# A change to a kernel

A Trainium2 kernel in Tile. Each change is traced through the code before it is run; then its result is given, and at the end why.

## The inputs

From the reference program:

~~~python
kernel_name = 'mk_prb_d1_jaxref_r8_fd708a'
_drawn_inputs = setup_inputs
def setup_inputs(seed: int=0):
    np.random.seed(seed)
    _w = jnp.asarray
    def _L0_attn_setup():
        import jax, jax.numpy as jnp
        import numpy as np
        N_HEADS = 16
        LOCAL_WINDOW = 64
        ROPE_BASE = 10000.0
        def _rotate_half(x):
            x1 = x[..., 0::2]
            x2 = x[..., 1::2]
            return jnp.stack((-x2, x1), axis=-1).reshape(x.shape)
        def _rope_cache(T, hd, dtype):
            half = hd // 2
            inv_freq = 1.0 / ROPE_BASE ** (jnp.arange(half, dtype=dtype) / half)
            t = jnp.arange(T, dtype=dtype)
            freqs = t[:, None] * inv_freq[None, :]
            cos = jnp.repeat(jnp.cos(freqs), 2, axis=-1)
            sin = jnp.repeat(jnp.sin(freqs), 2, axis=-1)
            return (cos, sin)
        key = jax.random.key(seed)
        k1, k2, k3, k4 = jax.random.split(key, 4)
        B, T, C = (2, 256, 128)
        x = jax.random.normal(k1, (B, T, C), dtype=jnp.float32)
        Wqkv = jax.random.normal(k2, (3 * C, C), dtype=jnp.float32) * 0.02
        Wproj = jax.random.normal(k3, (C, C), dtype=jnp.float32) * 0.02
        bproj = jax.random.normal(k4, (C,), dtype=jnp.float32) * 0.02
        return {'x': x, 'Wqkv': Wqkv, 'Wproj': Wproj, 'bproj': bproj}
    _L0_attn_in = _L0_attn_setup()
    def _L0_ffn_setup():
        import jax, jax.numpy as jnp
        import numpy as np
        NUM_EXPERTS = 8
        TOP_K = 2
        D = 128
        H = 4 * D
        B, S = (4, 256)
        key = jax.random.key(seed)
        ks = jax.random.split(key, 8)
        s = 0.02
        return {'x': jax.random.normal(ks[0], (B, S, D), dtype=jnp.float32), 'gate_w': jax.random.normal(ks[1], (NUM_EXPERTS, D), dtype=jnp.float32) * s, 'gate_b': jnp.zeros((NUM_EXPERTS,), dtype=jnp.float32), 'w1': jax.random.normal(ks[2], (NUM_EXPERTS, D, H), dtype=jnp.float32) * s, 'b1': jnp.zeros((NUM_EXPERTS, H), dtype=jnp.float32), 'w2': jax.random.normal(ks[3], (NUM_EXPERTS, H, D), dtype=jnp.float32) * s, 'b2': jnp.zeros((NUM_EXPERTS, D), dtype=jnp.float32)}
    _L0_ffn_in = _L0_ffn_setup()
    _d = {'L0_attn_x': _L0_attn_in['x'], 'L0_attn_Wqkv': _L0_attn_in['Wqkv'], 'L0_attn_Wproj': _L0_attn_in['Wproj'], 'L0_attn_bproj': _L0_attn_in['bproj'], 'L0_ffn_gate_w': _L0_ffn_in['gate_w'], 'L0_ffn_gate_b': _L0_ffn_in['gate_b'], 'L0_ffn_w1': _L0_ffn_in['w1'], 'L0_ffn_b1': _L0_ffn_in['b1'], 'L0_ffn_w2': _L0_ffn_in['w2'], 'L0_ffn_b2': _L0_ffn_in['b2']}
    _x0 = _d['L0_attn_x']
    _d['L0_attn_x'] = jax.random.normal(jax.random.fold_in(jax.random.key(seed), 1), (32, 256, 128), dtype=_x0.dtype)
    del _x0
    return _d
def setup_inputs(seed=0):
    import zlib
    import numpy as np
    out = dict(_drawn_inputs(seed))
    spreads = {'L0_ffn_gate_b': (0.0, 0.1), 'L0_ffn_b1': (0.0, 0.48), 'L0_ffn_b2': (0.0, 0.1)}
    factors = {'L0_attn_Wqkv': 6.39, 'L0_attn_Wproj': 6.27, 'L0_attn_bproj': 2.773}
    for name, (base, spread) in spreads.items():
        noise = np.random.default_rng([zlib.crc32(name.encode()), seed]).standard_normal(out[name].shape)
        drawn = base * np.exp(spread * noise) if base else spread * noise
        out[name] = jnp.asarray(drawn.astype(out[name].dtype))
    for name, factor in factors.items():
        out[name] = (out[name] * factor).astype(out[name].dtype)
    return out
~~~

## The kernel

This version passes the check below. Parts that the changes do not touch are left out, as marked.

~~~python
import math
from contextlib import ExitStack
import numpy as np
import concourse.bass as bass
import concourse.tile as tile
from concourse import mybir
from concourse.masks import make_identity
from concourse._compat import with_exitstack
F32 = mybir.dt.float32
I32 = mybir.dt.int32
BF16 = mybir.dt.bfloat16
AF = mybir.ActivationFunctionType
ALU = mybir.AluOpType
AX = mybir.AxisListType
PSUM = bass.MemoryType.PSUM
P = 128
NH = 16
HD = 8
WIN = 64
T = 256
NE = 8
EPS = 1e-5
ROPE_BASE = 10000.0
NEG = -1.0e30
TB = 512
NT = TB // P
BT = 256
NF, NHB, NHU = 57, 21, 14
NB = NF + NHB
HT = BT // 2
ER = 8192 + HT
NI = NHB - NHU
NG = 4
HB = 64
NR = HB + 12
C_COS = 0
C_SIN = 256
C_HEAD = 512
C_MQ = 516
C_MK = 772
C_PICK = 964
C_PRE = 1220
C_TIE = 1348
C_NUM = 1356
C_BASE = 1364
C_RUN = C_BASE + NE
C_BLK = C_RUN + 17 * NE
C_AT = C_BLK + NB
C_ROW = C_AT + NB
C_VOID = C_ROW + 128
C_ALL = C_VOID + 15
ROW = 130
def constants():
    f = np.float32
    c = np.zeros((P, C_ALL), f)
    p = np.arange(P)
    e = np.arange(NE)
    c[:, C_PRE : C_PRE + P] = p[:, None] < p[None, :]
    c[:, C_TIE : C_TIE + NE] = NE - e
    c[:, C_HEAD : C_HEAD + 4] = (p % 4)[:, None] == np.arange(4)[None, :]
    c[:, C_NUM : C_NUM + NE] = e
    n = np.arange(NB)
    c[:, C_BLK : C_BLK + NB] = np.where(n < NF, n, n - NF)
    c[:, C_AT : C_AT + NB] = np.where(n < NF, BT * n, HT * (n - NF - NHU) + NE * ER)
    c[:, C_ROW : C_ROW + 128] = p[:, None] + P * np.arange(128)[None, :]
    c[:, C_BASE : C_BASE + NE] = ER * e
    c[:, C_RUN : C_RUN + 17 * NE] = np.arange(17 * NE) % 17 > 0
    c[:, C_VOID : C_VOID + 15] = 2 * 8192 + HT * np.arange(15)[None, :] + p[:, None]
    r = (p % HB)[:, None]
    k = np.arange(2 * HB)[None, :]
    ok = (k >= r) & (k <= r + WIN)
    c[:, C_MQ : C_MQ + 2 * HB] = np.where(ok & (k >= HB), f(0), f(NEG))
    c[:, C_MQ + 2 * HB : C_MQ + 4 * HB] = np.where(ok, f(0), f(NEG))
    q = np.arange(HB)[None, :]
    c[:, C_MK : C_MK + HB] = np.where(q >= r, f(0), f(NEG))
    c[:, C_MK + HB : C_MK + 2 * HB] = np.where(q <= r, f(0), f(NEG))
    c[:, C_MK + 2 * HB : C_MK + 3 * HB] = NEG
    for i in range(4):
        at = C_PICK + HB * i
        c[:HB, at : at + HB] = np.eye(HB, dtype=f)
        c[HB + 3 * i : HB + 3 * i + 3, at : at + HB] = 1
    half = HD // 2
    inv = f(1.0) / f(ROPE_BASE) ** (np.arange(half, dtype=f) / f(half))
    freq = np.arange(T, dtype=f)[None, :] * inv[p % 32 // 8][:, None]
    c[:, C_COS : C_COS + T] = np.cos(freq)
    c[:, C_SIN : C_SIN + T] = np.sin(freq) * np.where(p % 8 < 4, f(-1), f(1))[:, None]
    return c, np.zeros((P, 2 * P), f)
@with_exitstack
def tile_layer(
# ... lines 90 to 100 left out
    b2: bass.AP,
    cst: bass.AP,
    zero: bass.AP,
    out: bass.AP,
):
    nc = tc.nc
    B, _, D = x.shape
    H = w1.shape[2]
    NHC = H // P
    NU = B * T // TB
    NN = NU * NT
    GN = NN // NG
    WROW = H + NHC * D + D
    xf = x.rearrange("b t d -> (b t) d")
    of = out.rearrange("b t d -> (b t) d")
    keep = ctx.enter_context(tc.tile_pool(name="keep", bufs=1))
    def kept(name, shape, dtype=F32):
        return keep.tile(shape, dtype, tag=name, name=name)
    EN = mybir.EngineType
# ... lines 120 to 123 left out
    def pool(name, bufs, **kw):
        return pools.enter_context(tc.tile_pool(name=name, bufs=bufs, **kw))
    fixed, work = pool("fixed", 1), pool("work", 2)
# ... lines 127 to 129 left out
    xnp = early.enter_context(tc.tile_pool(name="xnp", bufs=1))
    small = early.enter_context(tc.tile_pool(name="small", bufs=2))
    xns = [xnp.tile([P, NT, ROW], F32, tag=f"xn{u}", name=f"xn{u}") for u in range(NU)]
    raw = ExitStack()
    rawp = raw.enter_context(tc.tile_pool(name="raw", bufs=1))
    ident = kept("ident", [P, P])
    make_identity(nc, ident)
    c = kept("c", [P, C_ALL])
    wqkv_n = rawp.tile([P, 3, D], F32, tag="wqkv_n", name="wqkv_n")
    gw_n = rawp.tile([NE, D], F32, tag="gw_n", name="gw_n")
    wproj_n = rawp.tile([P, D], F32, tag="wproj_n", name="wproj_n")
    gb = kept("gb", [P, NE])
    b1_n = kept("b1_n", [NE, H])
    b2_n = rawp.tile([NE, D], F32, tag="b2_n", name="b2_n")
    bp_n = rawp.tile([NE, D], F32, tag="bp_n", name="bp_n")
# ... lines 145 to 147 left out
    nc.scalar.dma_start(out=b2_n, in_=b2)
    xs = [kept(f"x{u}", [P, NT, D]) for u in range(NU)]
    def load_x(u, tiles=slice(0, NT)):
        at = u * TB
        nc.sync.dma_start(
            out=xs[u][:, tiles, :],
            in_=xf[at + tiles.start * P : at + tiles.stop * P, :].rearrange(
                "(n p) d -> p n d", p=P
            ),
        )
    load_x(0, slice(0, 2))
    nc.sync.dma_start(out=wqkv_n, in_=wqkv.rearrange("(t p) c -> p t c", p=P))
    nc.sync.dma_start(out=c[:, 0:C_MQ], in_=cst[:, 0:C_MQ])
    load_x(0, slice(2, 4))
    nc.sync.dma_start(out=c[:, C_MQ:C_PICK], in_=cst[:, C_MQ:C_PICK])
    load_x(1)
    nc.sync.dma_start(out=c[:, C_PICK:C_ALL], in_=cst[:, C_PICK:C_ALL])
    nc.sync.dma_start(out=wproj_n, in_=wproj)
    def loads_late():
        for u in range(2, NU):
            yield False
            load_x(u)
            if u == 2:
                nc.sync.dma_start(out=b1_n, in_=b1)
    xs_d = tc.dram_tile([NE * ER + NI * HT, ROW], F32, name="xs_d")
    ys_d = tc.dram_tile([2 * B * T + (NE + NI) * HT, D], F32, name="ys_d")
    w_d = tc.dram_tile([NE, P, WROW], F32, name="w_d")
    b2_d = tc.dram_tile([NE, D], F32, name="b2_d")
    cos = c[:, C_COS : C_COS + T].unsqueeze(1).to_broadcast([P, 2, T])
    sin = c[:, C_SIN : C_SIN + T].unsqueeze(1).to_broadcast([P, 2, T])
    wT = kept("wT", [P, 3, D])
    gwT = kept("gwT", [P, NE])
    wpT = kept("wpT", [P, D])
    nhalf = kept("nhalf", [P, NT])
    w_all = kept("w_all", [P, NN, NE])
    goes = kept("goes", [P, 2, NN, 2], I32)
    slot = kept("slot", [P, NN, 2], I32)
    run = kept("run", [P, NE, GN + 1])
    ends = kept("ends", [1, NE], I32)
    exps = kept("exps", [1, 2, NB], I32)
    b1_b = kept("b1_b", [P, NHC, NB])
    ones = kept("ones", [P, P])
    xnT = [kept(f"xnT{u}", [P, TB]) for u in range(NU)]
    def weights(misc):
        pw = misc("pw")
        for t in range(3):
            nc.tensor.transpose(pw[:, t * D : (t + 1) * D], wqkv_n[:, t, :], ident)
        for t in (1, 0):
            natural = pw[:, t * D : (t + 1) * D].rearrange(
                "p (i s d) -> p i d s", i=4, s=4
            )
            nc.vector.tensor_copy(
                wT[:, t, :].rearrange("p (i d s) -> p i d s", i=4, d=HD), natural
            )
        nc.vector.tensor_copy(wT[:, 2, :], pw[:, 2 * D : 3 * D])
    def weights_gates(misc):
        pw2 = misc("pw2")
        nc.tensor.matmul(pw2[:, 0:NE], lhsT=gw_n, rhs=ident[0:NE, 0:NE], start=True, stop=True)
        nc.vector.tensor_copy(gwT, pw2[:, 0:NE])
    def weights_late(misc):
        pw3 = misc("pw3")
        nc.tensor.transpose(pw3[:, 0:D], wproj_n, ident)
        nc.vector.tensor_copy(wpT, pw3[:, 0:D])
        nc.vector.tensor_add(b2_n, b2_n, bp_n)
        nc.sync.dma_start(out=b2_d[:, :], in_=b2_n)
    mq = kept("mq", [P, 2, 2 * HB], BF16)
    unit = kept("unit", [P, P], BF16)
    unit2 = kept("unit2", [P, HB], BF16)
    pick_i = kept("pick_i", [NR, 4, HB], BF16)
    own, nxt, non = (slice(C_MK + HB * n, C_MK + HB * (n + 1)) for n in range(3))
    def masks():
        nc.vector.tensor_copy(
            mq, c[:, C_MQ : C_MQ + 4 * HB].rearrange("p (n k) -> p n k", n=2)
        )
        nc.vector.tensor_copy(unit2[0:HB, :], ident[0:HB, 0:HB])
        nc.vector.tensor_copy(unit2[HB:P, :], ident[HB:P, HB:P])
    def masks_late():
        nc.vector.tensor_copy(unit, ident)
        nc.vector.tensor_copy(
            pick_i, c[0:NR, C_PICK : C_PICK + 4 * HB].rearrange("p (i k) -> p i k", i=4)
        )
    def norm(u, lo=0, hi=NT):
        tiles, nt, name = slice(lo, hi), hi - lo, f"{u}_{lo}"
        st = small.tile([P, NT, 6], F32, tag="st", name=f"st{name}")
        mv = small.tile([P, NT, 2], F32, tag="mv", name=f"mv{name}")
        for n in range(nt):
            if n % 2 == 0:
                yield True
            nc.vector.bn_stats(st[:, n, :], xs[u][:, lo + n, :])
            nc.vector.bn_aggr(mv[:, n, :], st[:, n, :])
        ve = small.tile([P, NT], F32, tag="ve", name=f"ve{name}")
        nc.vector.tensor_scalar_add(ve[:, 0:nt], mv[:, 0:nt, 1], EPS)
        rstd = small.tile([P, NT], F32, tag="rstd", name=f"rstd{name}")
        att.then(
            lambda: nc.gpsimd.tensor_tensor(rstd[:, 0:nt], ve[:, 0:nt], nhalf[:, 0:nt], ALU.pow)
        )
        yield False
        off = small.tile([P, NT], F32, tag="off", name=f"off{name}")
        nc.vector.scalar_tensor_tensor(
            off[:, 0:nt], mv[:, 0:nt, 0], -1.0, rstd[:, 0:nt], ALU.mult, ALU.mult
        )
        xn = xns[u]
        for n in range(nt):
            nc.scalar.activation(
                xn[:, lo + n, 0:D], xs[u][:, lo + n, :], AF.Identity,
                bias=off[:, n : n + 1], scale=rstd[:, n : n + 1],
            )
        yield False
        pt = misc(f"pt{name}")
        for n in range(nt):
            nc.tensor.transpose(pt[:, n * P : (n + 1) * P], xn[:, lo + n, 0:D], ident)
        nc.scalar.copy(xnT[u][:, lo * P : hi * P], pt[:, 0 : nt * P])
        yield False
        pg = misc(f"pg{name}")
        for n in range(nt):
            nc.tensor.matmul(
                pg[:, n * NE : (n + 1) * NE], lhsT=xnT[u][:, (lo + n) * P : (lo + n + 1) * P],
                rhs=gwT, start=True, stop=True,
            )
        nc.vector.tensor_add(
            w_all[:, u * NT + lo : u * NT + hi, :],
            pg[:, 0 : nt * NE].rearrange("p (n e) -> p n e", e=NE),
            gb.unsqueeze(1).to_broadcast([P, nt, NE]),
        )
    def route(g, rt, misc):
        tiles = slice(g * GN, (g + 1) * GN)
        def temp(name, shape, dtype=F32):
            return rt.tile(shape, dtype, tag=name, name=f"{name}_{g}")
        def wide(a):
            return a.unsqueeze(2).to_broadcast([P, GN, NE])
# ... lines 278 to 297 left out
        both = temp("both", [P, GN, NE])
# ... lines 299 to 308 left out
        row = temp("row", [P, GN, NE])
# ... lines 310 to 334 left out
    def blocks(rt, misc):
        yield False
        def temp(name, shape, dtype=F32):
            return rt.tile(shape, dtype, tag=name, name=name)
        after, base = run[:, :, GN], c[:, C_BASE : C_BASE + NE]
        def steps_of(name, more, size):
            n_i = temp(f"{name}_i", [P, NE], I32)
            nc.vector.scalar_tensor_tensor(n_i, after, float(more), base, ALU.add, ALU.subtract)
            nc.vector.tensor_single_scalar(
                n_i, n_i, size.bit_length() - 1, ALU.arith_shift_right
            )
            n = temp(name, [P, NE])
            nc.vector.tensor_copy(n, n_i)
            return n
# ... lines 349 to 351 left out
        def bounds(n, count):
            nc.vector.tensor_tensor_scan(
                f[:, n + 1, :], ones[:, 0:NE], count, 0.0, ALU.mult, ALU.add
            )
            nc.vector.tensor_sub(f[:, n, :], f[:, n + 1, :], count)
# ... lines 357 to 414 left out
    def numbers(u, k):
        nc.gpsimd.tensor_copy(
            xns[u][:, :, D:].bitcast(I32), goes[:, k, u * NT : (u + 1) * NT, :]
        )
    def spread_tile(n, k):
        spread.append(
            nc.gpsimd.indirect_dma_start(
                out=xs_d,
                out_offset=bass.IndirectOffsetOnAxis(ap=slot[:, n, k : k + 1], axis=0),
                in_=xns[n // NT][:, n % NT, :],
                in_offset=None,
            )
        )
    def apart(transfers, name):
        transfers = [t.ins for t in transfers]
        for t in transfers:
            tc.add_to_no_dep_group(name, t)
        for t in transfers:
            tc.declare_no_dep(t, group=name, reason="rows of their own")
    class Attention:
        def __init__(self, us, pools):
            self.us = us
            self.work, self.ps_m, self.ps_y, self.ps_s, fixed = pools
            self.fixed = fixed
            self.vsts, self.kms, self.qms, self.rss = [], [], [], []
            self.qk, self.half = {}, {}
            self.seqs = {}
            self.ended = set()
            self.added = set()
            self.warmed = []
            self.later = []
            self.past = []
        def then(self, work):
            self.later.append(work)
        def flush(self):
            for work in self.later:
                work()
            self.later.clear()
        def clear(self, n):
            fixed = self.fixed
            def put(a, value):
                if n == 0:
                    nc.gpsimd.memset(a, value)
                else:
                    some = ident[:, 0:1].to_broadcast(a.shape)
                    nc.scalar.activation(a, some, AF.Identity, bias=value, scale=0.0)
            vst = fixed.tile([P, 3, 4, 2, 32], F32, tag=f"vst{n}", name=f"vst{n}")
            put(vst.rearrange("p n i o k -> p (n i o k)"), 1.0)
            self.vsts.append(vst)
            if n > 0:
                km = fixed.tile([P, 4, HB + T], F32, tag=f"km{n}", name=f"km{n}")
                put(km.rearrange("p s t -> p (s t)"), 0.0)
                self.kms.append(km)
            qm = fixed.tile([P, 4, T], F32, tag=f"qm{n}", name=f"qm{n}")
            put(qm.rearrange("p s t -> p (s t)"), 0.0)
            self.qms.append(qm)
        def masks(self, n):
            yield False
            fixed = self.fixed
            pair = []
            self.rss.append(pair)
            for o, kinds in enumerate(((own, nxt, own, nxt), (non, own, nxt, own))):
                rs = fixed.tile([NR, 4, T], BF16, tag=f"rs{n}{o}", name=f"rs{n}{o}")
                for j, kind in enumerate(kinds):
                    nc.scalar.copy(
                        rs[0:HB, :, j * HB : (j + 1) * HB],
                        c[0:HB, kind].unsqueeze(1).to_broadcast([HB, 4, HB]),
                    )
                pair.append(rs)
                yield False
        def misc(self, name, dtype=F32):
            return self.ps_m.tile(
                [P, 2048 // mybir.dt.size(dtype)], dtype, tag="misc", name=name
            )
        def project(self, u, t, halves=slice(0, 2), alone=False):
            name = f"{'qk'[t]}{u}_{halves.start}"
            a = self.misc(f"p{name}")
            to = slice(halves.start * T, halves.stop * T)
            nc.tensor.matmul(a[:, to], lhsT=wT[:, t, :], rhs=xnT[u][:, to], start=True, stop=True)
            if (u, t) not in self.half:
                self.half[u, t] = [
                    self.work.tile(
                        [P, 2, T], F32, tag=("qT", "kT")[t], name=f"r{name}", bufs=2 + t
                    ),
                    self.work.tile([P, 2, T], F32, tag="rot", name=f"rot{name}"),
                ]
            ra, rb = (x[:, halves, :] for x in self.half[u, t])
            nc.vector.stream_shuffle(
                rb.rearrange("p b t -> p (b t)"), a[:, to], [n ^ 4 for n in range(32)]
            )
            if alone:
                nc.vector.tensor_mul(rb, rb, sin[:, halves, :])
            else:
                self.then(lambda: nc.gpsimd.tensor_mul(rb, rb, sin[:, halves, :]))
            nc.vector.tensor_mul(
                ra, a[:, to].rearrange("p (b t) -> p b t", t=T), cos[:, halves, :]
            )
        def sum(self, u, t, halves=slice(0, 2)):
            ra, rb = self.half[u, t]
            nc.vector.tensor_add(ra[:, halves, :], ra[:, halves, :], rb[:, halves, :])
            self.qk[u, t] = ra
        def alone(self, z, t, queues=(nc.sync,)):
            a = self.qk[z // 2, t][:, z % 2, :]
            to = (self.qms, self.kms)[t][z % 3]
            at = HB * t
            for s in range(4):
                queues[s % len(queues)].dma_start(
                    out=to[s::4, s, at : at + T], in_=a[s::4, :]
                )
        def alone_first(self):
            a = self.qk[0, 1][:, 0, :]
            for s in range(4):
                nc.scalar.activation(
                    self.kms[0][:, s, HB:], a, AF.Identity,
                    scale=c[:, C_HEAD + s : C_HEAD + s + 1],
                )
        def warm(self, n, tag="sl"):
            ps = self.ps_s.tile([P, 2, 4, P], F32, tag=tag, name=f"warm{len(self.warmed)}")
            self.warmed.append(n)
            some = ident.bitcast(BF16)
            for k in range(n):
                nc.tensor.matmul(
                    ps[:, k % 2, :, :], lhsT=some[:, 0:P],
                    rhs=some[:, 0:P].unsqueeze(1).to_broadcast([P, 4, P]),
                    start=True, stop=True, skip_group_check=True,
                )
        def v(self, z):
            u, t0 = z // 2, z % 2 * T
            pv = self.misc(f"pv{z}")
            for n in range(2):
# ... lines 545 to 548 left out
                )
            for rows, tiles, frm in (
                (slice(0, P), slice(0, 2), slice(0, 2)),
                (slice(0, HB), slice(2, 3), slice(1, 2)),
                (slice(HB, P), slice(2, 3), slice(0, 1)),
            ):
                flat = self.vsts[z % 3][rows, tiles].rearrange("p n i o k -> p (n i o k)")
                step = flat.ap[-1][0]
                n = tiles.stop - tiles.start
                nc.scalar.copy(
                    bass.AP(
                        tensor=flat.tensor, offset=flat.offset,
                        ap=[flat.ap[0], [64 * step, 4 * n], [48 * step, 2], [step, 16]],
                    ),
                    pv[rows, frm.start * P : frm.stop * P].rearrange(
                        "p (i o k) -> p i o k", o=2, k=16
                    ),
                )
        def high(self, z, m, ip):
            q, km = self.qk[z // 2, 0][:, z % 2, :], self.kms[z % 3]
            ps = self.ps_s.tile([P, 2, 4, P], F32, tag="sh", name=f"sh{z}_{m}{ip}")
            def masks():
                for ii in range(2):
                    half = slice(HB * ii, HB * ii + HB)
                    for h in range(2):
                        which = 0 if m == 0 and h == 0 else 1
                        nc.tensor.matmul(
                            ps[HB * h : HB * h + HB, ii, :, :],
                            lhsT=unit2[half, :],
                            rhs=mq[half, which, :].unsqueeze(1).to_broadcast([HB, 4, 2 * HB]),
                            start=True, stop=False, skip_group_check=True,
                        )
            def scores():
                for h in range(2):
                    t = 2 * m + h
                    for ii in range(2):
                        r = slice(32 * (2 * ip + ii), 32 * (2 * ip + ii) + 32)
                        nc.tensor.matmul(
                            ps[HB * h : HB * h + HB, ii, :, :],
                            lhsT=q[r, t * HB : (t + 1) * HB],
                            rhs=km[r, :, t * HB : (t + 2) * HB],
                            start=False, stop=True, skip_group_check=True,
                        )
                        yield
            def drain():
                if (m, ip) == (0, 0):
                    self.seqs[z] = dict(
                        mx=self.work.tile([P, 2, 4, 4], F32, tag="mx", name=f"mx{z}")
                    )
                mx = self.seqs[z]["mx"][:, m, 2 * ip : 2 * ip + 2, :]
                nc.vector.tensor_reduce(mx, ps, AX.X, ALU.max, negate=True)
                self.past.append(mx[0:1, 0, 0:1])
            return masks, scores, drain
        def parts(self, z):
            mx = self.seqs[z]["mx"]
            pc = self.work.tile([P, 2, 4, 4, 3], BF16, tag="pc", name=f"pc{z}")
            at = [pc[:, :, :, :, n].rearrange("p m s i -> p m i s") for n in range(3)]
            rest = self.work.tile([P, 2, 4, 4], F32, tag="rest", name=f"rest{z}")
            nc.vector.tensor_copy(at[0], mx)
            nc.vector.tensor_sub(rest, mx, at[0])
            nc.vector.tensor_copy(at[1], rest)
            nc.vector.tensor_sub(at[2], rest, at[1])
            self.seqs[z]["pc"] = pc
            self.past.append(pc[0:1, 0, 0, 0, 2:3])
        def parts_rows(self, z, both=False):
            pc = self.seqs[z]["pc"]
            pm = self.misc(f"pm{z}", BF16)
            for s in range(4):
                for m in range(2):
                    nc.tensor.transpose(
                        pm[HB:NR, s * T + m * P : s * T + m * P + P],
                        pc[:, m, s, :, :].rearrange("p i n -> p (i n)"), unit,
                    )
            for n, rs in enumerate(self.rss[z % 2]):
                (nc.vector.tensor_copy if both and n else nc.scalar.copy)(
                    rs[HB:NR, :, :], pm[HB:NR, :].rearrange("p (s t) -> p s t", s=4)
                )
        def less(self, z, n, ip, tag="sl"):
            k, qm, rs = self.qk[z // 2, 1][:, z % 2, :], self.qms[z % 3], self.rss[z % 2]
            ps = self.ps_s.tile([P, 2, 4, P], F32, tag=tag, name=f"sl{z}_{n}{ip}")
            def masks():
                for ii in range(2):
                    for e in range(2):
                        nc.tensor.matmul(
                            ps[HB * e : HB * e + HB, ii, :, :],
                            lhsT=pick_i[:, 2 * ip + ii, :],
                            rhs=rs[e][:, :, n * P : (n + 1) * P],
                            start=True, stop=False, skip_group_check=True,
                        )
            def scores():
                does = ((0, 0, 0, P), (1, 1, HB, P)) if n == 0 else (
                    (0, 2, 0, P), (1, 1, 0, HB), (1, 3, HB, P))
                for e, kt, lo, hi in does:
                    for ii in range(2):
                        r = slice(32 * (2 * ip + ii), 32 * (2 * ip + ii) + 32)
                        nc.tensor.matmul(
                            ps[HB * e : HB * e + HB, ii, :, lo:hi],
                            lhsT=k[r, kt * HB : (kt + 1) * HB],
                            rhs=qm[r, :, n * P + lo : n * P + hi],
                            start=False, stop=True, skip_group_check=True,
                        )
                        yield
            def drain():
                pr = self.work.tile([P, 2, 4, P], F32, tag="pr", name=f"pr{z}_{n}{ip}", bufs=3)
                nc.scalar.activation(pr, ps, AF.Exp, scale=1.0 / math.sqrt(HD))
                self.seqs[z]["pr", n, ip] = pr
            return masks, scores, drain
        def values(self, z, n):
            q = self.seqs[z]
            py = self.ps_y.tile([P, 4, P], F32, tag="y", name=f"y{z}_{n}")
            for tile_, lo, hi in ((0, 0, P),) if n == 0 else ((2, 0, HB), (1, HB, P)):
                for o in range(2):
                    for i in range(4):
                        nc.tensor.matmul(
                            py[32 * i : 32 * i + 32, 2 * o : 2 * o + 2, lo:hi],
                            lhsT=self.vsts[z % 3][:, tile_, i, o, :],
                            rhs=q["pr", n, i // 2][:, i % 2, 2 * o : 2 * o + 2, lo:hi],
                            start=True, stop=True, skip_group_check=True,
                        )
            if n == 0:
                q["yt"] = self.work.tile([P, 4, 8, 32], F32, tag="yt", name=f"yt{z}", bufs=1)
# ... lines 670 to 674 left out
        def divide(self, z):
            flat = self.seqs[z]["yt"].rearrange("p s n k -> p (s n k)")
            step = flat.ap[-1][0]
            def view(at, ap):
                return bass.AP(
                    tensor=flat.tensor, offset=flat.offset + at * step,
                    ap=[flat.ap[0]] + [[x * step, y] for x, y in ap],
                )
            rc = self.work.tile([P, 4, 8], F32, tag="rc", name=f"rc{z}")
            nc.vector.reciprocal(rc, view(30, [(248, 4), (32, 8)]))
            yn = self.work.tile([P, 8, 4, HD], F32, tag="yn", name=f"yn{z}", bufs=1)
# ... lines 686 to 690 left out
            yT = self.work.tile([P, T], F32, tag="yT", name=f"yT{z}")
# ... lines 692 to 708 left out
        def out(self, z):
            u, b = z // 2, z % 2
            nc.sync.dma_start(
                out=of[z * T : (z + 1) * T, :].rearrange("(n p) d -> p n d", p=P),
                in_=xs[u][:, 2 * b : 2 * b + 2, :],
            )
# ... lines 715 to 717 left out
            def live(y):
                return first <= y < stop
            def together(*works):
                works = [w for w in works if w is not None]
                for w in works:
                    w[0]()
                going = [w[1]() for w in works]
                while going:
                    going = [g for g in going if next(g, going) is not going]
                for w in reversed(works):
                    w[2]()
            def turn(z, r):
                self.now = z, r
                next(beside, None)
                self.flush()
                self.past.clear()
# ... lines 734 to 783 left out
    att = Attention(list(range(NU)), (work, ps_m, ps_y, ps_s, fixed))
    misc = att.misc
    nc.gpsimd.memset(nhalf, -0.5)
    att.kms.append(fixed.tile([P, 4, HB + T], F32, tag="km0", name="km0"))
# ... lines 788 to 791 left out
    for h in range(2):
        for _ in range(2):
            next(first[h])
        att.flush()
    next(first[0])
    weights(misc)
    att.warm(3)
    next(first[0])
    next(first[1])
    att.warm(2)
    masks()
    att.clear(0)
    att.project(0, 1, sides[0], alone=True)
    att.sum(0, 1, sides[0])
    next(first[1])
    att.alone_first()
    att.project(0, 0, sides[0], alone=True)
    att.sum(0, 0, sides[0])
    att.project(0, 1, sides[1])
    att.flush()
    second = norm(1)
    def opening():
        att.sum(0, 1, sides[1])
        att.project(0, 0, sides[1])
        att.clear(1)
        nc.gpsimd.memset(ones, 1.0)
        for _ in range(3):
            next(second)
        yield
        att.sum(0, 0, sides[1])
        weights_gates(misc)
        for _ in range(2):
            next(second)
        for g in first:
            for _ in g:
                pass
        yield
        masks_late()
        for _ in att.masks(0):
            pass
        att.clear(2)
        weights_late(misc)
        nc.gpsimd.tensor_copy(
            goes[:, :, :, 0], c[:, C_ROW : C_ROW + 2 * NN].rearrange("p (k n) -> p k n", k=2)
        )
        raw.close()
        yield
    def experts():
        with (
            tc.tile_pool(name="wt", bufs=5) as wt,
            tc.tile_pool(name="hid", bufs=2) as hid,
            tc.tile_pool(name="io", bufs=2) as io,
        ):
            def load(b):
                e = nc.sync.value_load(exps[0:1, 0, b : b + 1], min_val=0, max_val=NE - 1)
                n = 2 if b < NF else 1
                end = NE * ER - HT if b < NF else NE * ER + NI * HT
                r = nc.sync.value_load(
                    exps[0:1, 1, b : b + 1], min_val=0, max_val=end - n * P
                )
                x = wt.tile([P, 2, ROW], F32, tag="xg", name=f"xg{b}")[:, 0:n]
                nc.sync.dma_start(
                    out=x, in_=xs_d[bass.ds(r, n * P), :].rearrange("(p n) d -> p n d", n=n)
                )
                w = wt.tile([P, WROW], F32, tag="w", name=f"w{b}")
# ... lines 857 to 860 left out
            def turn(b, x):
                n = x.shape[1]
                pt = misc(f"pxg{b}")[:, 0 : n * P]
                for j in range(n):
                    nc.tensor.transpose(pt[:, j * P : (j + 1) * P], x[:, j, 0:D], ident)
                xT = io.tile([P, BT], F32, tag="xT", name=f"xgT{b}")[:, 0 : n * P]
                nc.vector.tensor_copy(xT, pt)
                at = io.tile([P, 2, 2], I32, tag="at", name=f"at{b}", bufs=4)[:, 0:n]
                nc.vector.tensor_copy(at, x[:, :, D:].bitcast(I32))
                return xT, at
            def up(b, xT, w):
                t = xT.shape[1]
                h = hid.tile([P, NHC, BT], F32, tag="h", name=f"h{b}")[:, :, 0:t]
                for k, tag in ((0, "sh"), (2, "sl")):
                    ph = ps_s.tile([P, 2, 4, P], F32, tag=tag, name=f"ph{b}_{k}").rearrange(
# ... lines 876 to 889 left out
            def down(b, h, w, at):
                m = at.shape[1]
                z = w[:, H : H + NHC * D].rearrange("p (k d) -> p k d", d=D)
                po = ps_y.tile([P, 4, P], F32, tag="y", name=f"po{b}").rearrange(
# ... lines 894 to 901 left out
                y = io.tile([P, 2, D], F32, tag="y", name=f"yg{b}", bufs=4)[:, 0:m]
# ... lines 903 to 942 left out
    def collect(fin):
        def rows(u):
            y = fin.tile([P, 2, NT, D], F32, tag="yc", name=f"yc{u}", bufs=3)
            for k in range(2):
                at = k * B * T + u * TB
                nc.sync.dma_start(
                    out=y[:, k], in_=ys_d[at : at + TB, :].rearrange("(n p) d -> p n d", p=P)
                )
            return y
        ahead = [rows(u) for u in range(3)]
        for _ in range(3):
# ... lines 954 to 965 left out
    def beside():
        yield from opening()
        rt = early.enter_context(tc.tile_pool(name="rt", bufs=1))
        void = rt.tile([P, NE, ROW], F32, tag="void", name="void")
        nc.gpsimd.memset(void, 0.0)
        def fill(first, n):
            at = C_VOID + first
            nc.gpsimd.tensor_copy(void[:, 0:n, D].bitcast(I32), c[:, at : at + n])
        def pack():
            for e in range(NE):
                yield False
                nc.sync.dma_start(out=w_d[e, :, 0:H], in_=w1[e])
                nc.sync.dma_start(
                    out=w_d[e, :, H : H + NHC * D].rearrange("p (k d) -> p k d", d=D),
                    in_=w2[e].rearrange("(k p) d -> p k d", p=P),
                )
                yield False
                nc.sync.dma_start(
                    out=w_d[e, :, H + NHC * D :], in_=b2_d[e : e + 1, :].to_broadcast([P, D])
                )
# ... lines 986 to 1000 left out
        def scatters():
            for g in range(NG):
                while g not in slots:
                    yield
                for n in range(2 * GN):
                    k, tile_ = n // GN, g * GN + n % GN
                    if n % NT == 0:
                        numbers(tile_ // NT, k)
                    nc.gpsimd.tensor_copy(gap, att.past[0] if n % 2 == 0 else att.past[-1])
                    spread_tile(tile_, k)
                    if n % 2:
                        yield
        going = [["norm1", second, False]]
        finished = {"norm0"}
        def begin(name, steps, urgent=False):
            entry = [name, steps, next(steps)]
            going.insert(0, entry) if urgent else going.append(entry)
        def go_on(entry):
            entry[2] = next(entry[1], None)
            if entry[2] is None:
                finished.add(entry[0])
                going.remove(entry)
        rows = NE * ER
        fill(NE, NI)
        spread.append(
            nc.sync.dma_start(
                out=xs_d[rows : rows + NI * HT, :].rearrange("(j p) d -> p j d", p=P),
                in_=void[:, 0:NI],
            )
        )
        transfers = scatters()
        u, g, last = 2, 0, False
        while next(transfers, transfers) is not transfers:
            z, r = att.now
            if (z, r) == (0, 3):
                begin("loads", loads_late())
            if (z, r) == (1, 1):
                begin("masks1", att.masks(1))
            if (z, r) == (3, 0):
                begin("pack", pack())
            room = ((2, 2, 0, 0) if z == 0 else (1, 1, 0, 1) if z % 2 else (2, 1, 0, 1))[r]
            light = [e for e in going if e[2] is False]
            for entry in light:
                go_on(entry)
            while room > 0:
                due = [e for e in going if e[2] is True and e not in light]
                if due:
                    go_on(due[0])
                elif u < NU:
                    begin(f"norm{u}", norm(u))
                    u += 1
                    continue
                else:
                    break
                room -= 1
            if g < NG and all(f"norm{n}" in finished for n in range(NU // NG * (g + 1))):
                begin(f"route{g}", route(g, rt, misc), urgent=True)
                g += 1
            slots.extend(n for n in range(NG) if f"route{n}" in finished and n not in slots)
            if len(slots) == NG and not last:
                begin("blocks", blocks(rt, misc))
                last = True
            if "blocks" in finished and "fills" not in [e[0] for e in going] + list(finished):
# ... lines 1064 to 1070 left out
        yield from collect(late.enter_context(tc.tile_pool(name="fin", bufs=1)))
# ... lines 1072 to 1074 left out
_INS = [
# ... lines 1076 to 1078 left out
_OUTS = [((32, 256, 128), "float32")]
def kernel(**inputs):
# ... lines 1081 to 1087 left out
    for name, a in given.items():
        arrays[f"in_{name}_dram"] = a
        args.append(
            nc.dram_tensor(
# ... lines 1092 to 1094 left out
    for i, (shape, dtype) in enumerate(_OUTS):
        dt = mybir.dt.from_np(np.dtype(dtype))
        args.append(nc.dram_tensor(f"out_{i}_dram", shape, dt, kind="ExternalOutput").ap())
# ... lines 1098 to 1102 left out
~~~

## The check

Each version is built for the chip and then run in the instruction-level simulator with its race detector on. The run must end, and the outputs must be finite and agree with the reference within bounds. A version can fail by a data race, a semaphore race, a deadlock, NaN or inf, wrong values, a read of memory that it has not written, or a refusal by the build. The simulator fills memory that was never written with NaN and refuses most reads of bytes that still belong to an earlier tile. Tile gives a tile its slot at its first write; tiles of one tag take their slots in the order in which the code first writes them, while other ready work may be reordered; a deadlock over slots is found when the kernel is built.

## Change 1, to the kernel above

~~~diff
--- before.py
+++ after.py
@@ -31,18 +31,19 @@
 ER = 8192 + HT
 NI = NHB - NHU
 NG = 4
+Q = 32
+NK = 3 * Q
 HB = 64
-NR = HB + 12
+NR = 99
 C_COS = 0
 C_SIN = 256
 C_HEAD = 512
 C_MQ = 516
-C_MK = 772
-C_PICK = 964
-C_PRE = 1220
-C_TIE = 1348
-C_NUM = 1356
-C_BASE = 1364
+C_MK = 804
+C_PRE = 1124
+C_TIE = 1252
+C_NUM = 1260
+C_BASE = 1268
 C_RUN = C_BASE + NE
 C_BLK = C_RUN + 17 * NE
 C_AT = C_BLK + NB
@@ -66,19 +67,13 @@
     c[:, C_BASE : C_BASE + NE] = ER * e
     c[:, C_RUN : C_RUN + 17 * NE] = np.arange(17 * NE) % 17 > 0
     c[:, C_VOID : C_VOID + 15] = 2 * 8192 + HT * np.arange(15)[None, :] + p[:, None]
-    r = (p % HB)[:, None]
-    k = np.arange(2 * HB)[None, :]
-    ok = (k >= r) & (k <= r + WIN)
-    c[:, C_MQ : C_MQ + 2 * HB] = np.where(ok & (k >= HB), f(0), f(NEG))
-    c[:, C_MQ + 2 * HB : C_MQ + 4 * HB] = np.where(ok, f(0), f(NEG))
-    q = np.arange(HB)[None, :]
-    c[:, C_MK : C_MK + HB] = np.where(q >= r, f(0), f(NEG))
-    c[:, C_MK + HB : C_MK + 2 * HB] = np.where(q <= r, f(0), f(NEG))
-    c[:, C_MK + 2 * HB : C_MK + 3 * HB] = NEG
-    for i in range(4):
-        at = C_PICK + HB * i
-        c[:HB, at : at + HB] = np.eye(HB, dtype=f)
-        c[HB + 3 * i : HB + 3 * i + 3, at : at + HB] = 1
+    r = np.arange(Q)
+    up, to = (np.where(x, f(0), f(NEG)) for x in (r[None, :] <= r[:, None], r[None, :] >= r[:, None]))
+    all_, non = np.zeros((Q, Q), f), np.full((Q, Q), NEG, f)
+    rows = [non, non, up, non, all_, up, to, all_, up]
+    c[:, C_MQ : C_MQ + 3 * NK] = np.tile(np.concatenate(rows, 1), (4, 1))
+    rows = [non, non, non, to, all_, up, non, to, all_, up]
+    c[:, C_MK : C_MK + 10 * Q] = np.tile(np.concatenate(rows, 1), (4, 1))
     half = HD // 2
     inv = f(1.0) / f(ROPE_BASE) ** (np.arange(half, dtype=f) / f(half))
     freq = np.arange(T, dtype=f)[None, :] * inv[p % 32 // 8][:, None]
@@ -159,9 +154,9 @@
     nc.sync.dma_start(out=wqkv_n, in_=wqkv.rearrange("(t p) c -> p t c", p=P))
     nc.sync.dma_start(out=c[:, 0:C_MQ], in_=cst[:, 0:C_MQ])
     load_x(0, slice(2, 4))
-    nc.sync.dma_start(out=c[:, C_MQ:C_PICK], in_=cst[:, C_MQ:C_PICK])
+    nc.sync.dma_start(out=c[:, C_MQ:C_PRE], in_=cst[:, C_MQ:C_PRE])
     load_x(1)
-    nc.sync.dma_start(out=c[:, C_PICK:C_ALL], in_=cst[:, C_PICK:C_ALL])
+    nc.sync.dma_start(out=c[:, C_PRE:C_ALL], in_=cst[:, C_PRE:C_ALL])
     nc.sync.dma_start(out=wproj_n, in_=wproj)
     def loads_late():
         for u in range(2, NU):
@@ -210,22 +205,20 @@
         nc.vector.tensor_copy(wpT, pw3[:, 0:D])
         nc.vector.tensor_add(b2_n, b2_n, bp_n)
         nc.sync.dma_start(out=b2_d[:, :], in_=b2_n)
-    mq = kept("mq", [P, 2, 2 * HB], BF16)
+    mq = kept("mq", [P, 3, NK], BF16)
+    mk = kept("mk", [P, 10 * Q], BF16)
     unit = kept("unit", [P, P], BF16)
-    unit2 = kept("unit2", [P, HB], BF16)
-    pick_i = kept("pick_i", [NR, 4, HB], BF16)
-    own, nxt, non = (slice(C_MK + HB * n, C_MK + HB * (n + 1)) for n in range(3))
+    ones_b = kept("ones_b", [P, P], BF16)
+    def mk_at(n, g):
+        at = Q * (3 - g if n == 0 else 3 + -g % 4)
+        return slice(at, at + P)
     def masks():
-        nc.vector.tensor_copy(
-            mq, c[:, C_MQ : C_MQ + 4 * HB].rearrange("p (n k) -> p n k", n=2)
-        )
-        nc.vector.tensor_copy(unit2[0:HB, :], ident[0:HB, 0:HB])
-        nc.vector.tensor_copy(unit2[HB:P, :], ident[HB:P, HB:P])
-    def masks_late():
         nc.vector.tensor_copy(unit, ident)
         nc.vector.tensor_copy(
-            pick_i, c[0:NR, C_PICK : C_PICK + 4 * HB].rearrange("p (i k) -> p i k", i=4)
-        )
+            mq, c[:, C_MQ : C_MQ + 3 * NK].rearrange("p (m k) -> p m k", m=3)
+        )
+    def masks_late():
+        nc.vector.tensor_copy(mk, c[:, C_MK : C_MK + 10 * Q])
     def norm(u, lo=0, hi=NT):
         tiles, nt, name = slice(lo, hi), hi - lo, f"{u}_{lo}"
         st = small.tile([P, NT, 6], F32, tag="st", name=f"st{name}")
@@ -436,7 +429,7 @@
             self.us = us
             self.work, self.ps_m, self.ps_y, self.ps_s, fixed = pools
             self.fixed = fixed
-            self.vsts, self.kms, self.qms, self.rss = [], [], [], []
+            self.vsts, self.kms, self.qms, self.rss, self.pcs = [], [], [], [], []
             self.qk, self.half = {}, {}
             self.seqs = {}
             self.ended = set()
@@ -468,20 +461,11 @@
             qm = fixed.tile([P, 4, T], F32, tag=f"qm{n}", name=f"qm{n}")
             put(qm.rearrange("p s t -> p (s t)"), 0.0)
             self.qms.append(qm)
-        def masks(self, n):
-            yield False
-            fixed = self.fixed
-            pair = []
-            self.rss.append(pair)
-            for o, kinds in enumerate(((own, nxt, own, nxt), (non, own, nxt, own))):
-                rs = fixed.tile([NR, 4, T], BF16, tag=f"rs{n}{o}", name=f"rs{n}{o}")
-                for j, kind in enumerate(kinds):
-                    nc.scalar.copy(
-                        rs[0:HB, :, j * HB : (j + 1) * HB],
-                        c[0:HB, kind].unsqueeze(1).to_broadcast([HB, 4, HB]),
-                    )
-                pair.append(rs)
-                yield False
+        def maxima(self, n):
+            pc = self.fixed.tile([P, 2, 4, 4, Q], BF16, tag=f"pc{n}", name=f"pc{n}")
+            nc.gpsimd.memset(pc.rearrange("p m s i n -> p (m s i n)"), 0.0)
+            self.pcs.append(pc)
+            self.rss.append(self.fixed.tile([NR, 4, T], BF16, tag=f"rs{n}", name=f"rs{n}"))
         def misc(self, name, dtype=F32):
             return self.ps_m.tile(
                 [P, 2048 // mybir.dt.size(dtype)], dtype, tag="misc", name=name
@@ -569,24 +553,22 @@
             ps = self.ps_s.tile([P, 2, 4, P], F32, tag="sh", name=f"sh{z}_{m}{ip}")
             def masks():
                 for ii in range(2):
-                    half = slice(HB * ii, HB * ii + HB)
-                    for h in range(2):
-                        which = 0 if m == 0 and h == 0 else 1
+                    for j in range(4):
+                        r = slice(Q * (2 * ip + ii), Q * (2 * ip + ii) + Q)
                         nc.tensor.matmul(
-                            ps[HB * h : HB * h + HB, ii, :, :],
-                            lhsT=unit2[half, :],
-                            rhs=mq[half, which, :].unsqueeze(1).to_broadcast([HB, 4, 2 * HB]),
+                            ps[Q * j : Q * j + Q, ii, :, 0:NK],
+                            lhsT=unit[r, r],
+                            rhs=mq[r, min(4 * m + j, 2), :].unsqueeze(1).to_broadcast([Q, 4, NK]),
                             start=True, stop=False, skip_group_check=True,
                         )
             def scores():
-                for h in range(2):
-                    t = 2 * m + h
+                for j in range(4):
+                    at = m * P + j * Q
                     for ii in range(2):
-                        r = slice(32 * (2 * ip + ii), 32 * (2 * ip + ii) + 32)
+                        r = slice(Q * (2 * ip + ii), Q * (2 * ip + ii) + Q)
                         nc.tensor.matmul(
-                            ps[HB * h : HB * h + HB, ii, :, :],
-                            lhsT=q[r, t * HB : (t + 1) * HB],
-                            rhs=km[r, :, t * HB : (t + 2) * HB],
+                            ps[Q * j : Q * j + Q, ii, :, 0:NK],
+                            lhsT=q[r, at : at + Q], rhs=km[r, :, at : at + NK],
                             start=False, stop=True, skip_group_check=True,
                         )
                         yield
@@ -596,55 +578,64 @@
                         mx=self.work.tile([P, 2, 4, 4], F32, tag="mx", name=f"mx{z}")
                     )
                 mx = self.seqs[z]["mx"][:, m, 2 * ip : 2 * ip + 2, :]
-                nc.vector.tensor_reduce(mx, ps, AX.X, ALU.max, negate=True)
+                nc.vector.tensor_reduce(mx, ps[:, :, :, 0:NK], AX.X, ALU.max, negate=True)
                 self.past.append(mx[0:1, 0, 0:1])
             return masks, scores, drain
         def parts(self, z):
             mx = self.seqs[z]["mx"]
-            pc = self.work.tile([P, 2, 4, 4, 3], BF16, tag="pc", name=f"pc{z}")
+            pc = self.pcs[z % 2]
             at = [pc[:, :, :, :, n].rearrange("p m s i -> p m i s") for n in range(3)]
             rest = self.work.tile([P, 2, 4, 4], F32, tag="rest", name=f"rest{z}")
             nc.vector.tensor_copy(at[0], mx)
             nc.vector.tensor_sub(rest, mx, at[0])
             nc.vector.tensor_copy(at[1], rest)
             nc.vector.tensor_sub(at[2], rest, at[1])
-            self.seqs[z]["pc"] = pc
             self.past.append(pc[0:1, 0, 0, 0, 2:3])
         def parts_rows(self, z, both=False):
-            pc = self.seqs[z]["pc"]
+            pc, rs = self.pcs[z % 2], self.rss[z % 2]
             pm = self.misc(f"pm{z}", BF16)
             for s in range(4):
                 for m in range(2):
                     nc.tensor.transpose(
-                        pm[HB:NR, s * T + m * P : s * T + m * P + P],
-                        pc[:, m, s, :, :].rearrange("p i n -> p (i n)"), unit,
+                        pm[0:NR, s * T + m * P : s * T + m * P + P],
+                        pc[:, m, s, :, :].rearrange("p i n -> p (i n)")[:, 0:NR], unit,
                     )
-            for n, rs in enumerate(self.rss[z % 2]):
-                (nc.vector.tensor_copy if both and n else nc.scalar.copy)(
-                    rs[HB:NR, :, :], pm[HB:NR, :].rearrange("p (s t) -> p s t", s=4)
-                )
+            pm = pm[0:NR, :].rearrange("p (s t) -> p s t", s=4)
+            if both:
+                nc.scalar.copy(rs[:, 0:2], pm[:, 0:2])
+                nc.vector.tensor_copy(rs[:, 2:4], pm[:, 2:4])
+            else:
+                nc.scalar.copy(rs, pm)
         def less(self, z, n, ip, tag="sl"):
             k, qm, rs = self.qk[z // 2, 1][:, z % 2, :], self.qms[z % 3], self.rss[z % 2]
             ps = self.ps_s.tile([P, 2, 4, P], F32, tag=tag, name=f"sl{z}_{n}{ip}")
             def masks():
                 for ii in range(2):
-                    for e in range(2):
+                    r = slice(Q * (2 * ip + ii), Q * (2 * ip + ii) + 3)
+                    nc.tensor.matmul(
+                        ps[:, ii, :, :], lhsT=ones_b[r, :], rhs=rs[r, :, n * P : (n + 1) * P],
+                        start=True, stop=False, skip_group_check=True,
+                    )
+                for ii in range(2):
+                    r = slice(Q * (2 * ip + ii), Q * (2 * ip + ii) + Q)
+                    for j in range(4):
                         nc.tensor.matmul(
-                            ps[HB * e : HB * e + HB, ii, :, :],
-                            lhsT=pick_i[:, 2 * ip + ii, :],
-                            rhs=rs[e][:, :, n * P : (n + 1) * P],
-                            start=True, stop=False, skip_group_check=True,
+                            ps[Q * j : Q * j + Q, ii, :, :],
+                            lhsT=unit[r, r],
+                            rhs=mk[r, mk_at(n, j)].unsqueeze(1).to_broadcast([Q, 4, P]),
+                            start=False, stop=False, skip_group_check=True,
                         )
             def scores():
-                does = ((0, 0, 0, P), (1, 1, HB, P)) if n == 0 else (
-                    (0, 2, 0, P), (1, 1, 0, HB), (1, 3, HB, P))
-                for e, kt, lo, hi in does:
+                does = ((0, 0, 3), (1, 1, 4), (2, 2, 4), (3, 3, 4)) if n == 0 else (
+                    (4, 0, 3), (5, 1, 4), (2, 0, 1), (3, 0, 2), (6, 2, 4), (7, 3, 4))
+                for kt, lo, hi in does:
+                    g = kt % 4
                     for ii in range(2):
-                        r = slice(32 * (2 * ip + ii), 32 * (2 * ip + ii) + 32)
+                        r = slice(Q * (2 * ip + ii), Q * (2 * ip + ii) + Q)
                         nc.tensor.matmul(
-                            ps[HB * e : HB * e + HB, ii, :, lo:hi],
-                            lhsT=k[r, kt * HB : (kt + 1) * HB],
-                            rhs=qm[r, :, n * P + lo : n * P + hi],
+                            ps[Q * g : Q * g + Q, ii, :, Q * lo : Q * hi],
+                            lhsT=k[r, kt * Q : (kt + 1) * Q],
+                            rhs=qm[r, :, n * P + Q * lo : n * P + Q * hi],
                             start=False, stop=True, skip_group_check=True,
                         )
                         yield
@@ -815,6 +806,8 @@
         att.project(0, 0, sides[1])
         att.clear(1)
         nc.gpsimd.memset(ones, 1.0)
+        nc.gpsimd.memset(ones_b, 1.0)
+        att.maxima(0)
         for _ in range(3):
             next(second)
         yield
@@ -827,8 +820,7 @@
                 pass
         yield
         masks_late()
-        for _ in att.masks(0):
-            pass
+        att.maxima(1)
         att.clear(2)
         weights_late(misc)
         nc.gpsimd.tensor_copy(
@@ -1034,8 +1026,6 @@
             z, r = att.now
             if (z, r) == (0, 3):
                 begin("loads", loads_late())
-            if (z, r) == (1, 1):
-                begin("masks1", att.masks(1))
             if (z, r) == (3, 0):
                 begin("pack", pack())
             room = ((2, 2, 0, 0) if z == 0 else (1, 1, 0, 1) if z % 2 else (2, 1, 0, 1))[r]
~~~

### Trace

1. Hunks in order.
- Constants: Q=32, NK=96, NR=99, C_MQ 516..804, C_MK 804..1124, C_PRE 1124, C_PICK gone.
- `constants()`: 9 mask blocks for `mq`, 10 for `mk`, each tiled 4 times over partitions.
- The loads of `c` split at C_PRE.
- Kept tiles: `mq` [128,3,96], `mk` [128,320], `ones_b`; `unit2` and `pick_i` gone; `unit` is written in `masks()`.
- `Attention.masks` is replaced by `maxima`: fixed `pc{n}` [128,2,4,4,32] zeroed, one `rs{n}` [99,4,256].
- `high`: 32-row blocks, PSUM tag "sh", columns 0:96.
- `parts` and `parts_rows`: fixed `pc`, transposes into `pm[0:99]`, the `both` copy split over ScalarE and VectorE.
- `less`: a `ones_b` matmul, `mk` matmuls, new `does`.
- `opening` and `beside`: memsets, `maxima(0)`, `maxima(1)`, "masks1" removed.

2. Offsets. 516+288=804, 804+320=1124, 1124+128=1252, +8=1260, +8=1268. The three loads cover `c` without a gap.

3. Geometry of `high`. `ps` is [128,2,4,128] fp32, 4096 B per partition, so ii=0 is one bank and ii=1 the next. `km` has 64 zero columns first, so column `at+k` holds key `at+k-64`. For query `at+r`, block 0 needs k>=r (`to`), block 1 is open, block 2 needs k<=r (`up`). Kind `min(4m+j,2)`: at=0 gives [non,non,up], at=32 gives [non,all_,up], later blocks give [to,all_,up]. The last trip m=1, j=3 has at=224 and reads columns 224:320 of 320. The old rule `k >= r & k <= r+64` is reproduced.

4. Flags in `high`. Each mask matmul with `start=True` writes quadrant j of bank ii once, all four s in one instruction; the score matmul with `start=False` adds on the same columns. Each bank only ever receives row tile 2ip+ii, so no two row tiles meet in a bank. The reduce reads `ps[:, :, :, 0:NK]`, exactly the written columns.

5. Writers before first reads. `unit` moves to `masks()`, which runs before `opening`. `mk` is written in `masks_late`, where `pick_i` was written. `ones_b` and `pcs[0]` come in the first segment of `opening`, `pcs[1]` in the third. `run` is left out, so the turn of the first `parts(1)` is not shown. Pool "fixed" gains 4096 B for the two `pc` tiles and loses two `rs` tiles of 2048 B each, so it is unchanged.

6. Rows of `rs`. `(i n)` has index 32i+n; `[:, 0:99]` ends at i=3, n=2. Rows 32i..32i+2 carry the three parts of the negated maximum and the rest are memset zeros. The transposes write `pm[0:99]` in runs of 128 bf16, even and 4-byte aligned. `less` reads r = 32(2ip+ii)..+3; for ip=1, ii=1 that is 96:99, starting at partition 96 and inside 99 rows. All-ones `lhsT` [3,128] sums the three parts onto all 128 partitions, and `start=True` covers four quadrants of bank ii.

7. Masks in `less`, partition = key, column = query. Block order is 0-2 non, 3 to, 4 all_, 5 up, 6 non, 7 to, 8 all_, 9 up.
- n=0, g=0: blocks 3..6 = to, all_, up, non, against kt0 queries 0..3.
- n=0, g=3: blocks 0..3 = non, non, non, to, against kt3 range 3..4.
- n=1: `3 + -g % 4` gives 3, 6, 5, 4.
- g=0: to, all_, up, non for kt4, range 0..3.
- g=1: non, to, all_, up for kt5, range 1..4; column block 0 is masked, and keys 32..63 are out of reach of queries 128 and above.
- g=2: up, non, to, all_; kt2 takes block 0 (key 64+r, query 128+c, c<=r), kt6 takes blocks 2..4.
- g=3: all_, up, non, to; kt3 takes blocks 0..2, kt7 block 3.
The highest slice ends at 32·6+128=320. All eight match the window.

8. Does `values` pair these partitions with the right V rows? For n=1, columns 0:64 use `tile_` 2: rows 0:64 come from `frm` 1 (tokens 128..191), rows 64:128 from `frm` 0 (tokens 64..127). That is kt4, kt5, kt2, kt3 in quadrants 0..3. Columns 64:128 use tile 1, tokens 128..255, which is kt4..kt7. In columns 0:64 quadrant 2 holds kt2 or `non`, quadrant 3 holds kt3; in columns 64:128 they hold kt6 and `non` or kt7. The pairing holds, so the arithmetic is right.

9. The `both` branch. `misc` gives [128, 2048//2] = 1024 bf16 = 2048 B per partition, one bank. `nc.scalar.copy(rs[:, 0:2], pm[:, 0:2])` reads bytes 0..1023 and `nc.vector.tensor_copy(rs[:, 2:4], pm[:, 2:4])` reads bytes 1024..2047, both on partitions 0..98, quadrants 0-3. The Trainium skill, "PSUM — Partial Sum Buffer", states that two engines on one bank and quadrant collide even as readers of disjoint columns. Is the pair ordered? Before the change, both engines read the same region `pm[HB:NR, :]`; now the regions are disjoint, and so are the writes into `rs`, so no data dependency joins them. Tile's bank tracker serializes any same-bank pair of two engines within one tensor, and both reads are of tile `pm{z}`. That rule orders the pair. The call with `both=True` is in `run`, left out.

10. Partition ranges of the new copies. `rs` and `pm[0:NR]` start at partition 0 with 99 rows; source and destination start in the same quadrant. Matmul operands `ones_b[r]`/`rs[r]` and `unit[r, r]`/`mk[r]` share a start partition of 0, 32, 64 or 96, and outputs start at 32j, as the Trainium skill, "TensorE: Matmul & The Clock Gate", requires.

11. Row tiles across successive users of a bank. In `less`, bank ii sees row tile 2ip+ii from all three groups; the K=3 matmul spans 128 columns, and the 32-column ones that follow are in the same row tile. A slot reused between ip=0 and ip=1 waits on the drain that released it. Previously the masks had K=76 or 64 and the scores K=32 in one bank; the new form narrows this to a single row tile.

12. Reuse of fixed `pc`. `parts(z+2)` rewrites n=0..2 of `pcs[z % 2]` after the transposes of z read it, a tracked write-after-read. `self.past` holds `pc[0:1,0,0,0,2:3]`, which lies in SBUF and is written by the last `tensor_sub`. The removed "masks1" entry carried only ScalarE copies into the old `rs`; each `rs` is now written whole by `parts_rows` before `less` reads it.

13. Weighing. Masks, indices, PSUM flags and first writes all check out, and space barely moves. The riskiest new access is the split read of the one-bank `pm` by ScalarE and VectorE, closed by both copies slicing the single tile from `pm = self.misc(f"pm{z}", BF16)`, which falls under same-bank serialization. Residual risk lies in that pair being reported as a bank race, then in a build check on the 3-row matmul or the 99-row transpose. The forecast is a pass.

Verdict before the run: it passes the check (chance of passing: 70 in 100).

### Result

The version passed the check.

## Why change 1 passed

A near version failed with a data race:

~~~text
PsumBankConflict: PSUM bank conflict (core 0): PE WRITE(sh0_00_276) and the earlier PE WRITE(sh0_00_276) both use PSUM bank 6, partitions 0-31, and nothing orders them: the earlier instruction is PE instruction #52 and engine PE is only synchronized with PE instructions through #41. PSUM collision: two Tensor Engine matmuls from different row tiles (stationary operands at SBUF partitions 64 and 32, tiling mode 32x32) write the same PSUM bank quadrant (partitions 0-31 and 0-31) without ordering. The PE array runs different row tiles of one tiling mode concurrently; on trn2 this is NRT error 1004 (PSUM_COLLISION) at 4 or more fp32 columns per matmul and silently wrong sums at 1-2 columns.
[cut]
~~~

From that version to this one (the hunks that bear on the fault; one other is left out):

~~~diff
--- before.py
+++ after.py
@@ -69,26 +69,10 @@
     c[:, C_VOID : C_VOID + 15] = 2 * 8192 + HT * np.arange(15)[None, :] + p[:, None]
     r = np.arange(Q)
-    for o in range(2):
-        for g in range(4):
-            j = (g - 2 * o) % 4
-            rows = slice(Q * g, Q * g + Q)
-            for m in range(2):
-                at = C_MQ + NK * (2 * o + m)
-                for d in range(3):
-                    a = np.where(r[None, :] <= r[:, None], f(0), f(NEG)) if d == 0 else (
-                        np.zeros((Q, Q), f)) if d == 1 else (
-                        np.where(r[None, :] >= r[:, None], f(0), f(NEG)))
-                    if 4 * m + j < d:
-                        a = np.full((Q, Q), NEG, f)
-                    c[rows, at + Q * (2 - d) : at + Q * (3 - d)] = a
-                at = C_MK + P * (2 * o + m)
-                for q in range(4 * m, 4 * m + 4):
-                    d = (q - j) % 4
-                    a = np.where(r[None, :] >= r[:, None], f(0), f(NEG)) if d == 0 else (
-                        np.zeros((Q, Q), f)) if d == 1 else (
-                        np.where(r[None, :] <= r[:, None], f(0), f(NEG)))
-                    if d == 3 or q < d:
-                        a = np.full((Q, Q), NEG, f)
-                    c[rows, at + Q * (q - 4 * m) : at + Q * (q - 4 * m + 1)] = a
+    up, to = (np.where(x, f(0), f(NEG)) for x in (r[None, :] <= r[:, None], r[None, :] >= r[:, None]))
+    all_, non = np.zeros((Q, Q), f), np.full((Q, Q), NEG, f)
+    rows = [non, non, up, non, all_, up, to, all_, up]
+    c[:, C_MQ : C_MQ + 3 * NK] = np.tile(np.concatenate(rows, 1), (4, 1))
+    rows = [non, non, non, to, all_, up, non, to, all_, up]
+    c[:, C_MK : C_MK + 10 * Q] = np.tile(np.concatenate(rows, 1), (4, 1))
     half = HD // 2
     inv = f(1.0) / f(ROPE_BASE) ** (np.arange(half, dtype=f) / f(half))
@@ -222,17 +206,18 @@
         nc.vector.tensor_add(b2_n, b2_n, bp_n)
         nc.sync.dma_start(out=b2_d[:, :], in_=b2_n)
-    mq = kept("mq", [P, 2, 2, NK], BF16)
-    mk = kept("mk", [P, 2, 2, P], BF16)
+    mq = kept("mq", [P, 3, NK], BF16)
+    mk = kept("mk", [P, 10 * Q], BF16)
     unit = kept("unit", [P, P], BF16)
     ones_b = kept("ones_b", [P, P], BF16)
+    def mk_at(n, g):
+        at = Q * (3 - g if n == 0 else 3 + -g % 4)
+        return slice(at, at + P)
     def masks():
         nc.vector.tensor_copy(unit, ident)
         nc.vector.tensor_copy(
-            mq, c[:, C_MQ : C_MQ + 4 * NK].rearrange("p (o m k) -> p o m k", o=2, m=2)
+            mq, c[:, C_MQ : C_MQ + 3 * NK].rearrange("p (m k) -> p m k", m=3)
         )
     def masks_late():
-        nc.vector.tensor_copy(
-            mk, c[:, C_MK : C_MK + 4 * P].rearrange("p (o n q) -> p o n q", o=2, n=2)
-        )
+        nc.vector.tensor_copy(mk, c[:, C_MK : C_MK + 10 * Q])
     def norm(u, lo=0, hi=NT):
         tiles, nt, name = slice(lo, hi), hi - lo, f"{u}_{lo}"
@@ -570,9 +555,9 @@
                 for ii in range(2):
                     for j in range(4):
-                        r = slice(Q * ((j + 2 * ii) % 4), Q * ((j + 2 * ii) % 4) + Q)
+                        r = slice(Q * (2 * ip + ii), Q * (2 * ip + ii) + Q)
                         nc.tensor.matmul(
                             ps[Q * j : Q * j + Q, ii, :, 0:NK],
                             lhsT=unit[r, r],
-                            rhs=mq[r, ii, m, :].unsqueeze(1).to_broadcast([Q, 4, NK]),
+                            rhs=mq[r, min(4 * m + j, 2), :].unsqueeze(1).to_broadcast([Q, 4, NK]),
                             start=True, stop=False, skip_group_check=True,
                         )
@@ -627,18 +612,18 @@
             def masks():
                 for ii in range(2):
+                    r = slice(Q * (2 * ip + ii), Q * (2 * ip + ii) + 3)
+                    nc.tensor.matmul(
+                        ps[:, ii, :, :], lhsT=ones_b[r, :], rhs=rs[r, :, n * P : (n + 1) * P],
+                        start=True, stop=False, skip_group_check=True,
+                    )
+                for ii in range(2):
+                    r = slice(Q * (2 * ip + ii), Q * (2 * ip + ii) + Q)
                     for j in range(4):
-                        r = slice(Q * ((j + 2 * ii) % 4), Q * ((j + 2 * ii) % 4) + Q)
                         nc.tensor.matmul(
                             ps[Q * j : Q * j + Q, ii, :, :],
                             lhsT=unit[r, r],
-                            rhs=mk[r, ii, n, :].unsqueeze(1).to_broadcast([Q, 4, P]),
-                            start=True, stop=False, skip_group_check=True,
+                            rhs=mk[r, mk_at(n, j)].unsqueeze(1).to_broadcast([Q, 4, P]),
+                            start=False, stop=False, skip_group_check=True,
                         )
-                for ii in range(2):
-                    r = slice(Q * (2 * ip + ii), Q * (2 * ip + ii) + 3)
-                    nc.tensor.matmul(
-                        ps[:, ii, :, :], lhsT=ones_b[r, :], rhs=rs[r, :, n * P : (n + 1) * P],
-                        start=False, stop=False, skip_group_check=True,
-                    )
             def scores():
                 does = ((0, 0, 3), (1, 1, 4), (2, 2, 4), (3, 3, 4)) if n == 0 else (
~~~

The place most open to a break is PSUM bank sharing in `high`, where the mask matmuls and the score matmuls write the same `ps[Q * j : Q * j + Q, ii, :, 0:NK]`. The rule is in the message and in the Trainium skill, "PSUM — Partial Sum Buffer": two TensorE writes from different row tiles of one tiling mode into one bank and quadrant collide, and queue order does not separate them.

The near version took the mask operands at `Q * ((j + 2 * ii) % 4)`. For ip=0, ii=1, j=0 that is partition 64, while the score into the same quadrant 0 takes `Q * (2 * ip + ii)` = 32. That matches the message: stationary operands at 64 and 32, output partitions 0-31, tile `sh0_00_276`.

The passing line `r = slice(Q * (2 * ip + ii), Q * (2 * ip + ii) + Q)` in `masks` gives each bank a single row tile. This works because `np.tile(..., (4, 1))` puts every mask block on all four quadrants, and `min(4 * m + j, 2)` and `mk_at` choose the block by column.

`less` had the same rotated `r` in the near version, likely a second collision (not run); it carries the same fix. The pass is a simulator result and does not settle the chip.

The trace in hindsight. Step 4 decided it: "Each bank only ever receives row tile 2ip+ii", with step 11 doing the same for `less`. That closes the fault the near version met, though step 13 ranked the split `pm` read as riskiest instead.

Step 5 holds on space: "gains 4096 B for the two `pc` tiles". Each is 2·4·4·32 bf16 = 2048 B, so 4096 B is right.

The pass settles the build doubts on the 3-row matmul and the 99-row transpose. Step 9's call with `both=True` and step 5's turn of `parts(1)` rest on the left-out `run`.

To carry over. When several TensorE matmuls of one tiling mode write the same PSUM bank and quadrant, work out the SBUF start partition of each stationary operand and check that they are equal, or that a wait or an explicit drain orders the matmuls; program order on the engine does not separate different row tiles.
